# Gated triangular update followed by a top-two mixture of experts

A Trainium2 kernel in raw Bass, and a series of changes to it. Each change is traced through the code, then its result is given.

The kernel treats 128 x 128 positions of 32 channels as `G` = 8 groups of 16 columns, 512 elements per partition each, and each engine runs its own program. The tensor engine transposes, projects and contracts into PSUM banks; the scalar engine evacuates, squares and applies sigmoids; the vector engine reduces, normalises, routes and multiplies; the pool engine centres, masks, adds residuals and builds the replicated normalised input; the sync engine moves data in and out. Several buffers have two slots, chosen by group parity, and loops either unroll in Python or run as `Fori` over pairs of groups with the first turns peeled. Semaphores count upward for the whole kernel and order every exchange between engines. The helper `wait` leaves out a wait whose Python integer is 0 or less, and always emits one whose value depends on a `Fori` variable.

## The inputs

The reference program's inputs, by name, type and shape:

~~~text
x: float32 [1, 128, 128, 32]
L0_conv_Z_mask_row: float32 [1, 128, 128]
L0_conv_ln1_w: float32 [32]
L0_conv_ln1_b: float32 [32]
L0_conv_lrp_w: float32 [64, 32]
L0_conv_lrp_b: float32 [64]
L0_conv_gate_w: float32 [64, 32]
L0_conv_gate_b: float32 [64]
L0_conv_og_w: float32 [32, 32]
L0_conv_og_b: float32 [32]
L0_conv_ln2_w: float32 [32]
L0_conv_ln2_b: float32 [32]
L0_conv_op_w: float32 [32, 32]
L0_conv_out_bias: float32 [32]
L0_ffn_router_w: float32 [32, 8]
L0_ffn_router_b: float32 [8]
L0_ffn_expert_w: float32 [8, 32, 32]
L0_ffn_expert_b: float32 [8, 32]
~~~

## The kernel

This version passes the check below.

~~~python
from contextlib import ExitStack
import concourse.bass as bass
from concourse import mybir
P = 128
N = 128
C = 32
E = 8
R = P // C
F1 = 4 * C
G = 8
JG = N // G
W = JG * C
CH = JG // R
PARTS = 3
KW = R * PARTS * E
LN_C_EPS = 1e-6
LN_EPS = 1e-5
ALU = mybir.AluOpType
ACT = mybir.ActivationFunctionType
F32 = mybir.dt.float32
BF16 = mybir.dt.bfloat16
AX_X = mybir.AxisListType.X
EARLY = [("w1", R * F1), ("b1", R * F1), ("ln1_w", 1), ("ln1_b", 1), ("part", PARTS), ("ident", P),
         ("mask", N)]
LATE = [("w4", R * 2 * C), ("router", R * E), ("expert", 2 * C), ("eb", P), ("ln2_w", 1), ("ln2_b", 1),
        ("og_b", R * C), ("out_b", C), ("router_b", E), ("centre", P), ("sel", 2 * R * P), ("prio", E)]
def columns(parts):
    at, out = 0, {}
    for name, width in parts:
        out[name] = (at, width)
        at += width
    return out, at
def bass_metaformer(nc, x_k, x_i, early, late, out):
    ecol, EW = columns(EARLY)
    lcol, LW = columns(LATE)
    with ExitStack() as ctx:
        def sb(name, width, dt=F32):
            return ctx.enter_context(nc.sbuf_tensor(name, [P, width], dt))
        def sem(name):
            return ctx.enter_context(nc.semaphore(name))
        def grid(ap, inner=C):
            return ap.rearrange("p (j c) -> p j c", c=inner)
        ps = ctx.enter_context(nc.psum_tensor("ps", [P, 8, 512], F32))
        xk = sb("xk", N * C)
        xi = sb("xi", N * C)
        lr = sb("lr", 2 * C * N)
        tri = sb("tri", N * C)
        triF = sb("triF", N * C)
        x1 = xk
        x1F = lr[:, 0:N * C]
        x1c = lr[:, N * C:2 * N * C]
        early_sb = sb("early_sb", EW)
        late_sb = sb("late_sb", LW)
        ering = sb("ering", 2 * W)
        fring = sb("fring", 2 * W)
        gates = sb("gates", 4 * W)
        sq = sb("sq", 2 * W)
        stats = sb("stats", 4 * N)
        nmean, ssum, std, rstd = (stats[:, n * N:(n + 1) * N] for n in range(4))
        ones_b = sb("ones_b", P, BF16)
        ones_f = sb("ones_f", P)
        lnb = sb("lnb", P)
        w1 = sb("w1m", R * F1)
        split_a = sb("split_a", R * F1)
        split_b = sb("split_b", R * F1)
        part_b = sb("part_b", R * F1, BF16)
        bias1 = sb("bias1", R * F1, BF16)
        bias4 = sb("bias4", R * C, BF16)
        w4 = sb("w4m", R * 2 * C)
        w4in = sb("w4in", R * 2 * C)
        cb = sb("cb", C)
        rcm = sb("rcm", R * (C + E))
        ebp = sb("ebp", PARTS * P, BF16)
        selb = sb("selb", 2 * R * P, BF16)
        logit = sb("logit", N * E)
        tk = [sb(f"tk{n}", N * E) for n in range(3)]
        pair = sb("pair", 4 * N)
        w3 = sb("w3", N * PARTS * E, BF16)
        w3F = sb("w3F", N * N // R, BF16)
        xrep = sb("xrep", R * W)
        def ecp(name):
            a, w = ecol[name]
            return early_sb[:, a:a + w]
        def lcp(name):
            a, w = lcol[name]
            return late_sb[:, a:a + w]
        ident = ecp("ident")
        mask = ecp("mask")
        centre = lcp("centre")
        s_early = sem("early_loaded")
        s_late = sem("late_loaded")
        s_xk = [sem(f"xk_loaded{n}") for n in range(4)]
        s_xi = sem("xi_loaded")
        s_ones = sem("ones_ready")
        s_dve = sem("dve_step")
        s_mean = sem("mean_ready")
        s_sum = sem("sum_ready")
        s_cent = sem("centred")
        s_sq = sem("squares_ready")
        s_var = sem("variance_ready")
        s_std = sem("std_ready")
        s_lnb = sem("shift_ready")
        s_brow = sem("bias_row_ready")
        s_w1 = sem("w1_ready")
        s_xs = sem("scaled_ready")
        s_tp = sem("transposed")
        s_xT = sem("xT_ready")
        s_proj = sem("projected")
        s_gate = sem("gate_ready")
        s_gm = sem("masked_gate_ready")
        s_lr = sem("lr_ready")
        s_tri = sem("tri_bank_ready")
        s_trs = sem("tri_stored")
        s_trd = sem("tri_stored_by_vector")
        s_res = sem("residual_ready")
        s_t4 = sem("tri_transposed")
        s_f4 = sem("triF_ready")
        s_c4 = sem("tri_centred")
        s_q4 = sem("tri_squares_ready")
        s_v4 = sem("tri_sums_ready")
        s_w4 = sem("w4_ready")
        s_go = sem("gate_and_update_ready")
        s_gs = sem("out_gate_ready")
        s_u1 = sem("update_scaled")
        s_u2 = sem("update_shifted")
        s_u3 = sem("update_gated")
        s_x1 = sem("x1_ready")
        s_t5 = sem("x1_transposed")
        s_f5 = sem("x1F_ready")
        s_c5 = sem("x1_centred")
        s_q5 = sem("x1_squares_ready")
        s_l5 = sem("logits_ready")
        s_v5 = sem("x1_sums_ready")
        s_w3 = sem("expert_weights_ready")
        s_wt = sem("weights_transposed")
        s_wf = sem("w3F_ready")
        s_xh = sem("xhat_ready")
        s_rep = sem("xhat_replicated")
        s_xr = sem("xrep_ready")
        s_wb = sem("weights_spread")
        s_pr = sem("products_ready")
        s_y = sem("experts_summed")
        s_yf = sem("result_F_ready")
        s_bk = sem("result_transposed")
        s_o = sem("result_T_ready")
        s_out = [sem(f"out_stored{n}") for n in range(2)]
        s_rstd = sem("rstd_ready")
        s_diff = sem("logit_difference_ready")
        s_prob = sem("probabilities_ready")
        block = ctx.enter_context(nc.Block())
        SPREAD = [2, 3, 6, 7]
        def prod(slot, n):
            return (tri, triF)[slot][:, n * W:(n + 1) * W]
        def xhat4(slot):
            return xi[:, slot * R * W:(slot + 1) * R * W]
        yF = sq
        ident_b = sb("ident_b", P, BF16)
        def wait(eng, semaphore, value):
            if not isinstance(value, int) or value > 0:
                eng.wait_ge(semaphore, value)
        def groups(eng, body):
            body(0, 0)
            body(1, 1)
            with eng.Fori(1, G // 2) as turn:
                body(turn * 2, 0)
                body(turn * 2 + 1, 1)
        def ahead(eng, first, then):
            first(0, 0)
            first(1, 1)
            then(0, 0)
            first(2, 0)
            then(1, 1)
            with eng.Fori(1, G // 2 - 1) as turn:
                first(turn * 2 + 1, 1)
                then(turn * 2, 0)
                first(turn * 2 + 2, 0)
                then(turn * 2 + 1, 1)
            first(G - 1, 1)
            then(G - 2, 0)
            then(G - 1, 1)
        def half(slot, p):
            b = 4 * slot + 2 * p
            return ps[:, b:b + 2, :].rearrange("p b (r f) -> p (b r) f", f=F1)
        @block.sync
        def _(sp):
            sp.dma_start(early_sb[:, :], early).then_inc(s_early, 16)
            QW = N * C // 4
            for n in range(4):
                sp.dma_start(xk[:, n * QW:(n + 1) * QW], x_k[:, n * QW:(n + 1) * QW]).then_inc(s_xk[n], 16)
            sp.dma_start(late_sb[:, :], late).then_inc(s_late, 16)
            sp.dma_start(xi[:, :], x_i).then_inc(s_xi, 16)
            def store(g, slot):
                sp.wait_ge(s_o, g + 1)
                sp.dma_start(out[:, bass.ds(g * W, W)], ering[:, slot * W:(slot + 1) * W])\
                    .then_inc(s_out[slot], 16)
            groups(sp, store)
            for stored in s_out:
                sp.wait_ge(stored, 16 * G // 2)
        @block.gpsimd
        def _(pool):
            pool.memset(ones_b[:, :], 1.0).then_inc(s_ones, 1)
            pool.memset(ones_f[:, :], 1.0).then_inc(s_ones, 1)
            QJ = N // 4
            for n in range(4):
                pool.wait_ge(s_mean, n + 1)
                v = grid(xk[:, n * QJ * C:(n + 1) * QJ * C])
                m = nmean[:, n * QJ:(n + 1) * QJ].unsqueeze(2).broadcast_to([P, QJ, C])
                pool.tensor_tensor(v, v, m, ALU.add).then_inc(s_cent, 1)
            def masked(g, slot):
                for p in range(2):
                    pool.wait_ge(s_gate, 2 * g + (p + 1))
                    v = grid(gates[:, (2 * slot + p) * W:(2 * slot + p + 1) * W], 2 * C)
                    m = mask[:, bass.ds(g * JG + 8 * p, 8)].unsqueeze(2).broadcast_to([P, 8, 2 * C])
                    pool.tensor_tensor(v, v, m, ALU.mult).then_inc(s_gm, 1)
            groups(pool, masked)
            pool.wait_ge(s_xi, 16)
            pool.wait_ge(s_trs, 4)
            pool.wait_ge(s_trd, 4)
            def residual(g, slot):
                pool.tensor_tensor(xi[:, bass.ds(g * W, W)], xi[:, bass.ds(g * W, W)],
                                   tri[:, bass.ds(g * W, W)], ALU.add).then_inc(s_res, 1)
            groups(pool, residual)
            def shifted(g, slot):
                pool.wait_ge(s_u1, g + 1)
                v = grid(sq[:, slot * W:(slot + 1) * W])
                pool.tensor_tensor(v, v, cb[:, :].unsqueeze(1).broadcast_to([P, JG, C]), ALU.add)\
                    .then_inc(s_u2, 1)
            groups(pool, shifted)
            pool.wait_ge(s_rstd, 1)
            def xhat(g, slot):
                wait(pool, s_rep, 4 * g - 4)
                pool.tensor_tensor(xhat4(slot).rearrange("p (j e c) -> p j e c", e=R, c=C),
                                   grid(x1c)[:, bass.ds(g * JG, JG), :].unsqueeze(2).broadcast_to([P, JG, R, C]),
                                   rstd[:, bass.ds(g * JG, JG)].unsqueeze(2).unsqueeze(3).broadcast_to([P, JG, R, C]),
                                   ALU.mult).then_inc(s_xh, 1)
            groups(pool, xhat)
        @block.scalar
        def _(act):
            def square_quarter(n):
                act.wait_ge(s_cent, n + 1)
                act.activation(gates_q(n), xk[:, n * 1024:(n + 1) * 1024], ACT.Square).then_inc(s_sq, 1)
            def gates_q(n):
                return gates[:, (n % 2) * 1024:(n % 2 + 1) * 1024]
            for n in range(4):
                if n >= 2:
                    act.wait_ge(s_sum, n - 1)
                square_quarter(n)
            act.wait_ge(s_var, 1)
            act.activation(std, ssum, ACT.Sqrt).then_inc(s_std, 1)
            def evacuate(g, slot):
                act.wait_ge(s_tp, g + 1)
                act.activation(fring[:, slot * W:(slot + 1) * W], ps[:, 4 * slot, :], ACT.Copy).then_inc(s_xT, 1)
            def gate(g, slot):
                for p in range(2):
                    act.wait_ge(s_proj, 2 * g + (p + 1))
                    act.activation(grid(gates[:, (2 * slot + p) * W:(2 * slot + p + 1) * W], 2 * C),
                                   half(slot, p)[:, :, 0:2 * C], ACT.Sigmoid).then_inc(s_gate, 1)
            ahead(act, evacuate, gate)
            for b in range(0, 8, 2):
                act.wait_ge(s_tri, b + 1)
                act.activation(grid(tri[:, :])[:, :, 4 * b:4 * b + 4].rearrange("p j c -> p c j"),
                               ps[:, b, :].rearrange("p (c j) -> p c j", c=4), ACT.Copy).then_inc(s_trs, 1)
            def triF_copy(g, slot):
                act.wait_ge(s_t4, g + 1)
                act.activation(triF[:, bass.ds(g * W, W)], ps[:, slot, :], ACT.Copy).then_inc(s_f4, 1)
            def square4(g, slot):
                act.wait_ge(s_c4, g + 1)
                wait(act, s_v4, g - 1)
                act.activation(gates[:, slot * W:(slot + 1) * W], ps[:, 2 + slot, :], ACT.Square).then_inc(s_q4, 1)
            ahead(act, triF_copy, square4)
            act.wait_ge(s_var, 2)
            act.activation(std, ssum, ACT.Sqrt).then_inc(s_std, 1)
            def out_gate(g, slot):
                act.wait_ge(s_go, g + 1)
                wait(act, s_u3, g - 1)
                act.activation(grid(gates[:, slot * W:(slot + 1) * W]),
                               grid(ps[:, 4 + 2 * slot, :]),
                               ACT.Sigmoid).then_inc(s_gs, 1)
            groups(act, out_gate)
            def x1F_copy(g, slot):
                act.wait_ge(s_t5, g + 1)
                act.activation(x1F[:, bass.ds(g * W, W)], ps[:, slot, :], ACT.Copy).then_inc(s_f5, 1)
            def rc(slot):
                return ps[:, 2 + 2 * slot:4 + 2 * slot, 0:2 * R * (C + E)].rearrange("p b (j f) -> p b j f", f=C + E)
            def square5(g, slot):
                act.wait_ge(s_c5, g + 1)
                act.activation(x1c[:, bass.ds(g * W, W)].rearrange("p (b j c) -> p b j c", b=2, c=C),
                               rc(slot)[:, :, :, 0:C], ACT.Copy).then_inc(s_l5, 1)
                act.activation(logit[:, bass.ds(g * JG * E, JG * E)].rearrange("p (b j c) -> p b j c", b=2, c=E),
                               rc(slot)[:, :, :, C:C + E], ACT.Copy).then_inc(s_l5, 1)
                wait(act, s_v5, g - 1)
                act.activation(gates[:, (2 + slot) * W:(3 + slot) * W].rearrange("p (b j c) -> p b j c", b=2, c=C),
                               rc(slot)[:, :, :, 0:C], ACT.Square).then_inc(s_q5, 1)
            ahead(act, x1F_copy, square5)
            act.wait_ge(s_var, 3)
            act.activation(std, ssum, ACT.Sqrt).then_inc(s_std, 1)
            act.wait_ge(s_diff, 1)
            act.activation(pair[:, 2 * N:3 * N], pair[:, 0:N], ACT.Sigmoid, scale=-1.0).then_inc(s_prob, 1)
            act.activation(pair[:, 3 * N:4 * N], pair[:, 0:N], ACT.Sigmoid).then_inc(s_prob, 1)
            def w3F_copy(g, slot):
                act.wait_ge(s_wt, g + 1)
                act.activation(w3F[0:KW, bass.ds(g * W, W)], ps[0:KW, slot, 0:W // 2].bitcast(BF16),
                               ACT.Copy).then_inc(s_wf, 1)
            groups(act, w3F_copy)
            def replicate(g, slot):
                for r in range(R):
                    act.wait_ge(s_rep, 4 * g + (r + 1))
                    wait(act, s_pr, 8 * g + (2 * r - 6))
                    act.activation(xrep[:, r * W:(r + 1) * W], ps[:, r % 2, :], ACT.Copy).then_inc(s_xr, 1)
            def result(g, slot, stored):
                act.wait_ge(s_bk, g + 1)
                wait(act, s_out[slot], 16 * stored)
                act.activation(ering[:, slot * W:(slot + 1) * W], ps[:, 4 + slot, :], ACT.Copy).then_inc(s_o, 1)
            replicate(0, 0)
            replicate(1, 1)
            replicate(2, 0)
            result(0, 0, 0)
            replicate(3, 1)
            result(1, 1, 0)
            with act.Fori(2, G // 2) as turn:
                for n in range(2):
                    replicate(turn * 2 + n, n)
                    result(turn * 2 + (n - 2), n, turn - 1)
            result(G - 2, 0, G // 2 - 1)
            result(G - 1, 1, G // 2 - 1)
        @block.tensor
        def _(pe):
            pe.wait_ge(s_lnb, 1)
            pe.matmul(ps[:, 7, :], lnb[:, :], ecp("w1"), start=True, stop=True).then_inc(s_brow, 1)
            pe.wait_ge(s_w1, 1)
            def turn_x(g, slot):
                pe.wait_ge(s_xs, g + 1)
                wait(pe, s_lr, 2 * g - 2)
                for q in range(CH):
                    t = pe.transpose(ps[:, 4 * slot, q * P:(q + 1) * P],
                                     ering[:, slot * W + q * P:slot * W + (q + 1) * P], ident)
                t.then_inc(s_tp, 1)
            def project(g, slot):
                pe.wait_ge(s_xT, g + 1)
                for q in range(CH):
                    pe.matmul(ps[:, 4 * slot + q, :], fring[:, slot * W + q * P:slot * W + (q + 1) * P], w1[:, :],
                              start=True, stop=False)
                    m = pe.matmul(ps[:, 4 * slot + q, :], ones_b[:, :], bias1[:, :], start=False, stop=True)
                    if q % 2:
                        m.then_inc(s_proj, 1)
            ahead(pe, turn_x, project)
            pe.wait_ge(s_lr, 2 * G)
            for c in range(C):
                m = pe.matmul(ps[:, c // 4, (c % 4) * N:(c % 4 + 1) * N], lr[:, c * N:(c + 1) * N],
                              lr[:, (C + c) * N:(C + c + 1) * N], start=True, stop=True)
                if c % 4 == 3:
                    m.then_inc(s_tri, 1)
            def turn_tri(g):
                for q in range(CH):
                    t = pe.transpose(ps[:, g % 2, q * P:(q + 1) * P], tri[:, g * W + q * P:g * W + (q + 1) * P], ident)
                t.then_inc(s_t4, 1)
            def centre_tri(g):
                pe.wait_ge(s_f4, g + 1)
                if g >= 2:
                    pe.wait_ge(s_q4, g - 1)
                for q in range(CH):
                    m = pe.matmul(ps[:, 2 + g % 2, q * P:(q + 1) * P], triF[:, g * W + q * P:g * W + (q + 1) * P],
                                  centre, start=True, stop=True)
                m.then_inc(s_c4, 1)
            pe.wait_ge(s_trs, 4)
            pe.wait_ge(s_trd, 4)
            turn_tri(0)
            for g in range(G):
                if g + 1 < G:
                    if g >= 1:
                        pe.wait_ge(s_f4, g)
                    turn_tri(g + 1)
                centre_tri(g)
            pe.wait_ge(s_lnb, 2)
            pe.matmul(ps[:, 4, 0:R * 2 * C], lnb[:, :], lcp("w4"), start=True, stop=True).then_inc(s_brow, 1)
            pe.matmul(ps[:, 5, 0:R * 2 * C], centre, w4in[:, :], start=True, stop=True).then_inc(s_brow, 1)
            pe.matmul(ps[:, 6, 0:R * E], centre, lcp("router"), start=True, stop=True).then_inc(s_brow, 1)
            pe.wait_ge(s_w4, 1)
            def gate_update(g):
                if g >= 2:
                    pe.wait_ge(s_gs, g - 1)
                    pe.wait_ge(s_u1, g - 1)
                for q in range(CH):
                    chunk = triF[:, g * W + q * P:g * W + (q + 1) * P]
                    cols = slice(q * P, (q + 1) * P)
                    pe.matmul(ps[:, 4 + 2 * (g % 2), cols], chunk, w4[:, 0:P], start=True, stop=False)
                    pe.matmul(ps[:, 4 + 2 * (g % 2), cols], ones_b[:, :], bias4[:, :], start=False, stop=True)
                    m = pe.matmul(ps[:, 5 + 2 * (g % 2), cols], chunk, w4[:, P:2 * P], start=True, stop=True)
                m.then_inc(s_go, 1)
            for g in range(G):
                gate_update(g)
            def turn_x1(g):
                pe.wait_ge(s_x1, g + 1)
                for q in range(CH):
                    t = pe.transpose(ps[:, g % 2, q * P:(q + 1) * P], x1[:, g * W + q * P:g * W + (q + 1) * P], ident)
                t.then_inc(s_t5, 1)
            def centre_x1(g):
                pe.wait_ge(s_f5, g + 1)
                if g >= 2:
                    pe.wait_ge(s_q5, g - 1)
                elif g == 0:
                    pe.wait_ge(s_u1, G)
                    pe.wait_ge(s_gs, G)
                    pe.wait_ge(s_q4, G)
                for q in range(CH):
                    m = pe.matmul(ps[:, 2 + 2 * (g % 2) + q // 2, (q % 2) * R * (C + E):(q % 2 + 1) * R * (C + E)],
                                  x1F[:, g * W + q * P:g * W + (q + 1) * P], rcm[:, :], start=True, stop=True)
                m.then_inc(s_c5, 1)
            turn_x1(0)
            for g in range(G):
                if g + 1 < G:
                    if g >= 1:
                        pe.wait_ge(s_f5, g)
                    turn_x1(g + 1)
                centre_x1(g)
            pe.wait_ge(s_w3, 1)
            for g in range(G):
                if g >= 2:
                    pe.wait_ge(s_wf, g - 1)
                for q in range(CH):
                    n = g * CH + q
                    t = pe.transpose(ps[0:KW, g % 2, q * P // 2:(q + 1) * P // 2].bitcast(BF16),
                                     w3[:, n * KW:(n + 1) * KW], ident_b[:, :])
                t.then_inc(s_wt, 1)
            pe.wait_ge(s_wf, G)
            pe.wait_ge(s_q5, G)
            def spread(g, slot):
                pe.wait_ge(s_xh, g + 1)
                for r in range(R):
                    wait(pe, s_xr, 4 * g + (r - 1))
                    for q in range(CH):
                        at = (q * R + r) * P
                        t = pe.transpose(ps[:, r % 2, q * P:(q + 1) * P],
                                         xhat4(slot)[:, at:at + P], ident)
                    t.then_inc(s_rep, 1)
                    for h in range(2):
                        n = 2 * r + h
                        wait(pe, s_pr, 8 * g + (n - 3))
                        pe.matmul(ps[:, SPREAD[n % 4], :], selb[0:KW, (r * 2 + h) * P:(r * 2 + h + 1) * P],
                                  w3F[0:KW, bass.ds(g * W, W)], start=True, stop=True).then_inc(s_wb, 1)
            def sum_experts(g, slot):
                wait(pe, s_o, g - 1)
                for n in range(PARTS):
                    pe.matmul(ps[:, 4 + slot, :], ebp[0:KW, n * P:(n + 1) * P], w3F[0:KW, bass.ds(g * W, W)],
                              start=(n == 0), stop=False, skip_group_check=True)
                pe.wait_ge(s_pr, 8 * g + 8)
                for h in range(2):
                    for r in range(R):
                        m = pe.matmul(ps[C * r:C * r + C, 4 + slot, :], lcp("expert")[:, h * C:(h + 1) * C],
                                      prod(slot, 2 * r + h), start=False, stop=(h == 1), skip_group_check=True)
                m.then_inc(s_y, 1)
            def turn_back(g, slot):
                pe.wait_ge(s_yf, g + 1)
                for q in range(CH):
                    t = pe.transpose(ps[:, 4 + slot, q * P:(q + 1) * P],
                                     yF[:, slot * W + q * P:slot * W + (q + 1) * P], ident)
                t.then_inc(s_bk, 1)
            spread(0, 0)
            spread(1, 1)
            sum_experts(0, 0)
            spread(2, 0)
            sum_experts(1, 1)
            turn_back(0, 0)
            spread(3, 1)
            sum_experts(2, 0)
            turn_back(1, 1)
            with pe.Fori(2, G // 2) as turn:
                for n in range(2):
                    spread(turn * 2 + n, n)
                    sum_experts(turn * 2 + (n - 1), 1 - n)
                    turn_back(turn * 2 + (n - 2), n)
            sum_experts(G - 1, 1)
            turn_back(G - 2, 0)
            turn_back(G - 1, 1)
        @block.vector
        def _(dve):
            steps = [0]
            def link(ins):
                steps[0] += 1
                ins.then_inc(s_dve, 1)
                dve.wait_ge(s_dve, steps[0])
            def over(small, n, inner):
                return small.unsqueeze(2).broadcast_to([P, n, inner])
            def split_selected(value, other, part, to):
                sel = ecp("part")
                link(dve.tensor_copy(part, value))
                link(dve.tensor_scalar(other, part, sel[:, 0:1], None, ALU.mult))
                link(dve.tensor_tensor(value, value, part, ALU.subtract))
                link(dve.tensor_copy(part, value))
                link(dve.scalar_tensor_tensor(out=other, in0=part, scalar=sel[:, 1:2], in1=other,
                                              op0=ALU.mult, op1=ALU.add))
                link(dve.tensor_tensor(value, value, part, ALU.subtract))
                link(dve.tensor_copy(part, value))
                link(dve.scalar_tensor_tensor(out=to, in0=part, scalar=sel[:, 2:3], in1=other,
                                              op0=ALU.mult, op1=ALU.add))
            dve.wait_ge(s_early, 16)
            dve.wait_ge(s_ones, 2)
            dve.tensor_scalar(lnb[:, :], ones_f[:, :], ecp("ln1_b"), None, ALU.mult).then_inc(s_lnb, 1)
            link(dve.tensor_scalar(w1[:, :], ecp("w1"), ecp("ln1_w"), None, ALU.mult))
            QJ = N // 4
            for n in range(4):
                dve.wait_ge(s_xk[n], 16)
                link(dve.tensor_reduce(ssum[:, n * QJ:(n + 1) * QJ], grid(xk[:, n * QJ * C:(n + 1) * QJ * C]),
                                       AX_X, ALU.add))
                dve.tensor_scalar(nmean[:, n * QJ:(n + 1) * QJ], ssum[:, n * QJ:(n + 1) * QJ], -1.0 / C, None,
                                  ALU.mult).then_inc(s_mean, 1)
            dve.wait_ge(s_brow, 1)
            link(dve.tensor_tensor(split_a[:, :], ps[:, 7, :], ecp("b1"), ALU.add))
            split_selected(split_a[:, :], split_b[:, :], part_b[:, :], bias1[:, :])
            dve.tensor_copy(ident_b[:, :], ident).then_inc(s_w1, 1)
            for n in range(4):
                dve.wait_ge(s_sq, n + 1)
                link(dve.tensor_reduce(ssum[:, n * QJ:(n + 1) * QJ],
                                       grid(gates[:, (n % 2) * 1024:(n % 2 + 1) * 1024]), AX_X, ALU.add))
                dve.engine_nop().then_inc(s_sum, 1)
            def normaliser(scale, shift, turn):
                dve.tensor_scalar(ssum, ssum, scale, shift, ALU.mult, ALU.add).then_inc(s_var, 1)
                dve.wait_ge(s_std, turn)
                link(dve.reciprocal(rstd, std))
            normaliser((1.0 + LN_EPS) / C, LN_C_EPS * LN_EPS, 1)
            def scaled(g, slot):
                wait(dve, s_tp, g - 1)
                dve.tensor_tensor(grid(ering[:, slot * W:(slot + 1) * W]), grid(xk[:, :])[:, bass.ds(g * JG, JG), :],
                                  over(rstd[:, bass.ds(g * JG, JG)], JG, C), ALU.mult).then_inc(s_xs, 1)
            def gated(g, slot):
                for p in range(2):
                    dve.wait_ge(s_gm, 2 * g + (p + 1))
                    dve.tensor_tensor(lr[:, :].rearrange("p (f i) -> p i f", i=N)[:, bass.ds(g * JG + 8 * p, 8), :],
                                      half(slot, p)[:, :, 2 * C:4 * C],
                                      grid(gates[:, (2 * slot + p) * W:(2 * slot + p + 1) * W], 2 * C),
                                      ALU.mult).then_inc(s_lr, 1)
            ahead(dve, scaled, gated)
            dve.wait_ge(s_late, 16)
            dve.tensor_scalar(w4in[:, :], lcp("w4"), lcp("ln2_w"), None, ALU.mult)
            link(dve.tensor_scalar(lnb[:, :], ones_f[:, :], lcp("ln2_b"), None, ALU.mult))
            dve.engine_nop().then_inc(s_lnb, 1)
            link(dve.tensor_copy(split_a[:, 0:R * C], lcp("og_b")))
            split_selected(split_a[:, 0:R * C], split_b[:, 0:R * C], part_b[:, 0:R * C], bias4[:, :])
            link(dve.tensor_copy(selb[:, :], lcp("sel")))
            link(dve.tensor_copy(ebp[:, 0:P], lcp("eb")))
            link(dve.tensor_tensor(split_a[:, 0:P], lcp("eb"), ebp[:, 0:P], ALU.subtract))
            link(dve.tensor_copy(ebp[:, P:2 * P], split_a[:, 0:P]))
            link(dve.tensor_tensor(split_a[:, 0:P], split_a[:, 0:P], ebp[:, P:2 * P], ALU.subtract))
            link(dve.tensor_copy(ebp[:, 2 * P:3 * P], split_a[:, 0:P]))
            for b in range(1, 8, 2):
                dve.wait_ge(s_tri, b + 1)
                dve.tensor_copy(grid(tri[:, :])[:, :, 4 * b:4 * b + 4].rearrange("p j c -> p c j"),
                                ps[:, b, :].rearrange("p (c j) -> p c j", c=4)).then_inc(s_trd, 1)
            def sums(squares, done, at):
                def body(g, slot):
                    dve.wait_ge(squares, g + 1)
                    dve.tensor_reduce(ssum[:, bass.ds(g * JG, JG)], grid(gates[:, (at + slot) * W:(at + slot + 1) * W]),
                                      AX_X, ALU.add).then_inc(done, 1)
                return body
            groups(dve, sums(s_q4, s_v4, 0))
            dve.wait_ge(s_v4, G)
            dve.tensor_scalar(ssum, ssum, 1.0 / C, LN_EPS, ALU.mult, ALU.add).then_inc(s_var, 1)
            dve.wait_ge(s_brow, 4)
            rv = rcm[:, :].rearrange("p (r f) -> p r f", f=C + E)
            link(dve.tensor_tensor(cb[:, :], ps[:, 4, P:P + C], lcp("out_b"), ALU.add))
            link(dve.tensor_copy(w4[:, 0:P], lcp("w4")[:, 0:P]))
            link(dve.tensor_copy(w4[:, P:2 * P], ps[:, 5, P:2 * P]))
            link(dve.tensor_copy(rv[:, :, 0:C], centre.rearrange("p (r c) -> p r c", c=C)))
            dve.tensor_copy(rv[:, :, C:C + E], ps[:, 6, 0:R * E].rearrange("p (r e) -> p r e", e=E)).then_inc(s_w4, 1)
            dve.wait_ge(s_std, 2)
            link(dve.reciprocal(rstd, std))
            def update(g, slot):
                dve.wait_ge(s_go, g + 1)
                wait(dve, s_x1, g - 1)
                dve.tensor_tensor(grid(sq[:, slot * W:(slot + 1) * W]),
                                  grid(ps[:, 5 + 2 * slot, :]),
                                  over(rstd[:, bass.ds(g * JG, JG)], JG, C), ALU.mult).then_inc(s_u1, 1)
            def close(g, slot):
                dve.wait_ge(s_u2, g + 1)
                dve.wait_ge(s_gs, g + 1)
                v = sq[:, slot * W:(slot + 1) * W]
                dve.tensor_tensor(v, v, gates[:, slot * W:(slot + 1) * W], ALU.mult).then_inc(s_u3, 1)
                dve.wait_ge(s_res, g + 1)
                dve.wait_ge(s_u3, g + 1)
                dve.tensor_tensor(x1[:, bass.ds(g * W, W)], v, xi[:, bass.ds(g * W, W)], ALU.add).then_inc(s_x1, 1)
            ahead(dve, update, close)
            groups(dve, sums(s_q5, s_v5, 2))
            dve.wait_ge(s_v5, G)
            normaliser(1.0 / C, LN_EPS, 3)
            dve.engine_nop().then_inc(s_rstd, 1)
            dve.wait_ge(s_l5, 2 * G)
            lg, first, rest, second = (grid(t[:, :], E) for t in (logit, *tk))
            prio = lcp("prio").unsqueeze(1).broadcast_to([P, N, E])
            best, gap = pair[:, N:2 * N], pair[:, 0:N]
            p1, p2 = pair[:, 2 * N:3 * N], pair[:, 3 * N:4 * N]
            top = ssum
            link(dve.tensor_tensor(lg, lg, over(rstd, N, E), ALU.mult))
            link(dve.tensor_tensor(lg, lg, lcp("router_b").unsqueeze(1).broadcast_to([P, N, E]), ALU.add))
            def one_hot(values, largest, to):
                link(dve.tensor_reduce(largest, values, AX_X, ALU.max))
                link(dve.tensor_tensor(to, values, over(largest, N, E), ALU.is_equal))
                link(dve.tensor_tensor(to, to, prio, ALU.mult))
                link(dve.tensor_reduce(top, to, AX_X, ALU.max))
                link(dve.tensor_tensor(to, to, over(top, N, E), ALU.is_equal))
            one_hot(lg, best, first)
            link(dve.scalar_tensor_tensor(out=tk[1][:, :], in0=tk[0][:, :], scalar=-1e30, in1=logit[:, :],
                                          op0=ALU.mult, op1=ALU.add))
            one_hot(rest, gap, second)
            link(dve.tensor_tensor(gap, gap, best, ALU.subtract))
            dve.engine_nop().then_inc(s_diff, 1)
            dve.wait_ge(s_prob, 2)
            link(dve.tensor_tensor(first, first, over(p1, N, E), ALU.mult))
            link(dve.tensor_tensor(second, second, over(p2, N, E), ALU.mult))
            link(dve.tensor_tensor(first, first, second, ALU.add))
            w3v = w3[:, :].rearrange("p (j n e) -> p j n e", n=PARTS, e=E)
            link(dve.tensor_copy(w3v[:, :, 0, :], first))
            link(dve.tensor_tensor(first, first, w3v[:, :, 0, :], ALU.subtract))
            link(dve.tensor_copy(w3v[:, :, 1, :], first))
            link(dve.tensor_tensor(first, first, w3v[:, :, 1, :], ALU.subtract))
            dve.tensor_copy(w3v[:, :, 2, :], first).then_inc(s_w3, 1)
            def products(g, slot):
                wait(dve, s_y, g - 1)
                for r in range(R):
                    dve.wait_ge(s_xr, 4 * g + (r + 1))
                    for h in range(2):
                        n = 2 * r + h
                        dve.wait_ge(s_wb, 8 * g + (n + 1))
                        dve.tensor_tensor(prod(slot, n), ps[:, SPREAD[n % 4], :], xrep[:, r * W:(r + 1) * W],
                                          ALU.mult).then_inc(s_pr, 1)
            def add_x1(g, slot):
                dve.wait_ge(s_y, g + 1)
                wait(dve, s_bk, g - 1)
                dve.tensor_tensor(yF[:, slot * W:(slot + 1) * W], ps[:, 4 + slot, :],
                                  x1F[:, bass.ds(g * W, W)], ALU.add).then_inc(s_yf, 1)
            ahead(dve, products, add_x1)
_OUT = ((1, N, N, C), "float32")
def kernel(**inputs):
    import numpy as _np
    import concourse.bacc as _bacc
    from concourse import mybir as _mybir
    from concourse.bass_utils import run_bass_kernel_spmd as _run
    a = {k.replace("L0_conv_", "").replace("L0_ffn_", ""): _np.asarray(v) for k, v in inputs.items()}
    f32 = a["x"].dtype
    def blocks(m):
        out = _np.zeros((R, m.shape[0], R, m.shape[1]), f32)
        for r in range(R):
            out[r, :, r, :] = m
        return out.reshape(R * m.shape[0], R * m.shape[1])
    def rows(v, times=1):
        return _np.tile(v, times)[None, :].repeat(P, axis=0)
    def column(v):
        return _np.tile(v, R)[:, None]
    ident = _np.eye(P, dtype=f32)
    centre = blocks(_np.eye(C, dtype=f32) - _np.full((C, C), 1.0 / C, f32))
    part = _np.eye(P, PARTS, dtype=f32)
    sel = _np.zeros((R, PARTS, E, R, 2, R, C), f32)
    for r in range(R):
        for e in range(E):
            sel[r, :, e, r, e // R, e % R, :] = 1.0
    sel = _np.concatenate([sel.reshape(KW, -1), _np.zeros((P - KW, 2 * R * P), f32)])
    prio = rows(_np.arange(E, 0, -1).astype(f32))
    eb = _np.zeros((R, PARTS, E, R, C), f32)
    for r in range(R):
        eb[r, :, :, r, :] = a["expert_b"][None]
    eb = _np.concatenate([eb.reshape(KW, P), _np.zeros((P - KW, P), f32)])
    fields = {
        "w1": blocks(_np.concatenate([a["gate_w"].T, a["lrp_w"].T], axis=1)),
        "b1": rows(_np.concatenate([a["gate_b"], a["lrp_b"]]), R),
        "ln1_w": column(a["ln1_w"]), "ln1_b": column(a["ln1_b"]), "part": part, "ident": ident,
        "mask": a["Z_mask_row"][0].T,
        "w4": _np.concatenate([blocks(a["og_w"].T), blocks(a["op_w"].T)], axis=1),
        "router": blocks(a["router_w"]),
        "expert": a["expert_w"].reshape(2, R * C, C).transpose(1, 0, 2).reshape(P, 2 * C),
        "eb": eb, "ln2_w": column(a["ln2_w"]), "ln2_b": column(a["ln2_b"]),
        "og_b": rows(a["og_b"], R), "out_b": rows(a["out_bias"]), "router_b": rows(a["router_b"]),
        "centre": centre, "sel": sel, "prio": prio,
    }
    x = a["x"][0]
    arrays = {
        "in_x_k": _np.ascontiguousarray(x.transpose(1, 0, 2)).reshape(N, N * C),
        "in_x_i": _np.ascontiguousarray(x).reshape(N, N * C),
        "in_early": _np.ascontiguousarray(_np.concatenate([fields[n] for n, _ in EARLY], axis=1)),
        "in_late": _np.ascontiguousarray(_np.concatenate([fields[n] for n, _ in LATE], axis=1)),
    }
    nc = _bacc.Bacc("TRN2", target_bir_lowering=False, num_devices=1)
    args = [nc.dram_tensor(n, v.shape, _mybir.dt.from_np(v.dtype), kind="ExternalInput").ap()
            for n, v in arrays.items()]
    out = nc.dram_tensor("out_0", (N, N * C), _mybir.dt.from_np(_np.dtype(_OUT[1])), kind="ExternalOutput").ap()
    bass_metaformer(nc, *args, out)
    r = _run(nc, [arrays], core_ids=[0])
    return r.results[0]["out_0"].reshape(_OUT[0])
~~~

## The check

Each version is built for the chip and then run in the instruction-level simulator with its race detector on. The run must end, and the outputs must be finite and agree with the reference within bounds. A version can fail by a data race (a PSUM bank conflict among them), a semaphore race, a deadlock, NaN or inf, wrong values, a read of memory that it has not written, or a refusal by the build. The simulator fills memory that was never written with NaN and refuses most reads of bytes that still belong to an earlier tile.

## Change 1, to the kernel above

~~~diff
--- before.py
+++ after.py
@@ -313,11 +313,7 @@
                 act.activation(ering[:, slot * W:(slot + 1) * W], ps[:, 4 + slot, :], ACT.Copy).then_inc(s_o, 1)
             replicate(0, 0)
             replicate(1, 1)
-            replicate(2, 0)
-            result(0, 0, 0)
-            replicate(3, 1)
-            result(1, 1, 0)
-            with act.Fori(2, G // 2) as turn:
+            with act.Fori(1, G // 2) as turn:
                 for n in range(2):
                     replicate(turn * 2 + n, n)
                     result(turn * 2 + (n - 2), n, turn - 1)
@@ -458,13 +454,7 @@
             spread(0, 0)
             spread(1, 1)
             sum_experts(0, 0)
-            spread(2, 0)
-            sum_experts(1, 1)
-            turn_back(0, 0)
-            spread(3, 1)
-            sum_experts(2, 0)
-            turn_back(1, 1)
-            with pe.Fori(2, G // 2) as turn:
+            with pe.Fori(1, G // 2) as turn:
                 for n in range(2):
                     spread(turn * 2 + n, n)
                     sum_experts(turn * 2 + (n - 1), 1 - n)
~~~

The change drops the peeled second turn of the expert stage on the scalar and tensor engines and starts both `Fori` loops at 1. Two things are to be checked: whether the waits on `s_out` and `s_o` whose loop-computed value is 0 at turn 1 let the engine pass, and whether turn 1 issues the same `replicate`, `result`, `spread`, `sum_experts` and `turn_back` calls in the removed order.

`G // 2` is 4, so both loops now run turns 1, 2 and 3. The helper tests `if not isinstance(value, int) or value > 0:`, so a loop-computed value always emits a wait. At turn 1 `result` receives `turn - 1` and waits for `s_out[slot]` at 16 * 0 = 0. `sum_experts(turn * 2 + (n - 1), 1 - n)` with n = 0 is group 1 and waits for `s_o` at 0. A count is never below 0, so both waits are met on arrival, exactly where the peeled integers emitted none.

With turn = 1 the scalar engine issues `replicate(2, 0)`, `result(0, 0, 0)`, `replicate(3, 1)`, `result(1, 1, 0)`. The tensor engine issues spread of group 2, `sum_experts` of 1, `turn_back` of 0, then spread of 3, `sum_experts` of 2, `turn_back` of 1. Slots n and `1 - n` give the removed arguments in the removed order.

The one positive wait on `s_out` or `s_o` at turn 1, `s_o` at 1 before group 2's sums, is met by `result` of group 0, which follows `replicate` of group 2 and needs `s_bk` at 1 from the `turn_back` issued earlier. Turns 2 and 3 are untouched, so the sequence is complete and ordered.

Verdict: it passes the check.

Result: the version passed the check.

## Change 2, on top of change 1

~~~diff
--- before.py
+++ after.py
@@ -536,13 +536,13 @@
                 dve.wait_ge(s_tri, b + 1)
                 dve.tensor_copy(grid(tri[:, :])[:, :, 4 * b:4 * b + 4].rearrange("p j c -> p c j"),
                                 ps[:, b, :].rearrange("p (c j) -> p c j", c=4)).then_inc(s_trd, 1)
-            def sums(squares, done, at):
+            def sums(squares, done):
                 def body(g, slot):
                     dve.wait_ge(squares, g + 1)
-                    dve.tensor_reduce(ssum[:, bass.ds(g * JG, JG)], grid(gates[:, (at + slot) * W:(at + slot + 1) * W]),
+                    dve.tensor_reduce(ssum[:, bass.ds(g * JG, JG)], grid(gates[:, slot * W:(slot + 1) * W]),
                                       AX_X, ALU.add).then_inc(done, 1)
                 return body
-            groups(dve, sums(s_q4, s_v4, 0))
+            groups(dve, sums(s_q4, s_v4))
             dve.wait_ge(s_v4, G)
             dve.tensor_scalar(ssum, ssum, 1.0 / C, LN_EPS, ALU.mult, ALU.add).then_inc(s_var, 1)
             dve.wait_ge(s_brow, 4)
@@ -569,7 +569,7 @@
                 dve.wait_ge(s_u3, g + 1)
                 dve.tensor_tensor(x1[:, bass.ds(g * W, W)], v, xi[:, bass.ds(g * W, W)], ALU.add).then_inc(s_x1, 1)
             ahead(dve, update, close)
-            groups(dve, sums(s_q5, s_v5, 2))
+            groups(dve, sums(s_q5, s_v5))
             dve.wait_ge(s_v5, G)
             normaliser(1.0 / C, LN_EPS, 3)
             dve.engine_nop().then_inc(s_rstd, 1)
~~~

The change removes the `at` offset from `sums`, so both of its uses reduce `gates` at `slot * W`. Two things are to be checked: whether the `gates` columns that each `sums` body reads are those that `square4` or `square5` filled before `s_q4` or `s_q5` rose, and whether the waits on `s_v4` and `s_v5` keep each square's columns unwritten until they are reduced.

`square4` writes `gates[:, slot * W:(slot + 1) * W]`, columns 0 to 1023 over two slots, and `sums(s_q4, s_v4)` reads those same columns. `square5` writes `gates[:, (2 + slot) * W:(3 + slot) * W]`, columns 1024 to 2047, before raising `s_q5`. `sums(s_q5, s_v5)` now reads columns 0 to 1023 there as well. Their last writer is `out_gate`, so slot 0 holds the sigmoids of group 6 and slot 1 those of group 7.

In the first use `wait(act, s_v4, g - 1)` holds group g until group g - 2 is reduced, which keeps the slot intact. In the second, `wait(act, s_v5, g - 1)` counts reductions of other columns, so none of these squares is ever reduced, and those of the first six groups are overwritten. No race arises: `close` has already waited for `s_gs` at 8 before these reductions.

All eight groups of `ssum` therefore hold sums of 32 output gates taken from groups 6 and 7. `normaliser(1.0 / C, LN_EPS, 3)` turns them into `rstd`, which scales the router logits and `xhat`. The values stay finite, but the normalisation, the routing and the expert outputs are wrong.

Verdict: it gives wrong values.

Result: the version gave wrong values.

~~~text
output 0 (1, 128, 128, 32): relative error 9.690e-01 (under 2e-2 is asked for); farthest at (0, 103, 103, 15): 67.4478530883789 for 10.95414924621582
~~~

## Change 3, on top of change 1

~~~diff
--- before.py
+++ after.py
@@ -313,7 +313,11 @@
                 act.activation(ering[:, slot * W:(slot + 1) * W], ps[:, 4 + slot, :], ACT.Copy).then_inc(s_o, 1)
             replicate(0, 0)
             replicate(1, 1)
-            with act.Fori(1, G // 2) as turn:
+            replicate(2, 0)
+            result(0, 0, 0)
+            replicate(3, 1)
+            result(1, 1, 0)
+            with act.Fori(2, G // 2) as turn:
                 for n in range(2):
                     replicate(turn * 2 + n, n)
                     result(turn * 2 + (n - 2), n, turn - 1)
~~~

The change peels the second turn of the `replicate` and `result` sequence out of the scalar engine's loop, which then starts at 2, while the tensor engine's loop still starts at 1. Two things are to be checked: whether the scalar engine's calls keep an order that the tensor engine's waits on `s_xr` and `s_o` can meet, and whether each `result` waits for the right `s_out` count before writing `ering`.

The scalar engine now issues `replicate(2, 0)`, `result(0, 0, 0)`, `replicate(3, 1)`, `result(1, 1, 0)` before its loop, which runs turns 2 and 3. The tensor engine's turn 1 issues spread 2, sums 1, `turn_back` 0, spread 3, sums 2, `turn_back` 1. Within spread 2, `wait(pe, s_xr, 4 * g + (r - 1))` rises to 10, and `replicate(2, 0)` takes `s_xr` from 8 to 12, so it feeds that spread. `result(0, 0, 0)` needs `s_bk` at 1, from `turn_back` 0, and raises `s_o` to 1, which sums 2 awaits. `replicate(3, 1)` then serves spread 3, and `result(1, 1, 0)` needs `s_bk` at 2. No call waits for one that stands behind it on the other engine.

The peeled results pass `stored` as the integer 0, so no wait is emitted for the first output of either slot, when no store has read `ering`. Loop turns 2 and 3 pass 1 and 2, asking for 16 and 32; the last two calls pass 3, asking for 48. Each store adds 16 to its slot's semaphore, so before group g is written, every earlier store of its slot is complete.

Verdict: it passes the check.

Result: the version passed the check.

## Change 4, on top of change 1

~~~diff
--- before.py
+++ after.py
@@ -229,9 +229,8 @@
             pool.wait_ge(s_rstd, 1)
             def xhat(g, slot):
                 wait(pool, s_rep, 4 * g - 4)
-                pool.tensor_tensor(xhat4(slot).rearrange("p (j e c) -> p j e c", e=R, c=C),
-                                   grid(x1c)[:, bass.ds(g * JG, JG), :].unsqueeze(2).broadcast_to([P, JG, R, C]),
-                                   rstd[:, bass.ds(g * JG, JG)].unsqueeze(2).unsqueeze(3).broadcast_to([P, JG, R, C]),
+                pool.tensor_tensor(grid(fring[:, slot * W:(slot + 1) * W]), grid(x1c)[:, bass.ds(g * JG, JG), :],
+                                   rstd[:, bass.ds(g * JG, JG)].unsqueeze(2).broadcast_to([P, JG, C]),
                                    ALU.mult).then_inc(s_xh, 1)
             groups(pool, xhat)
         @block.scalar
~~~

The change makes `xhat` write one unreplicated product per group into `fring` in place of the R-fold replicated product in `xi`. Two things are to be checked: whether the wait on `s_rep` keeps `xhat` from overwriting a `fring` slot still to be read, and whether the transposes in `spread` read the buffer and layout that `xhat` has written when `s_xh` rises.

`spread` raises `s_rep` once per `r`, four times per group, and `wait(pool, s_rep, 4 * g - 4)` asks for 4 at group 2, so a slot is refilled only after group g - 2 has been transposed. The earlier readers of `fring` are the `project` matmuls. Pool reaches `xhat` after `s_rstd`, which the vector engine raises once all eight `s_q5` squares are in, and those squares follow `centre_x1` matmuls issued after `project`. Matmuls complete in program order, as the Trainium skill's page on TensorE states, so no `fring` slot is overwritten early.

`spread` still transposes `xhat4(slot)[:, at:at + P]`, and `xhat4` returns `xi[:, slot * R * W:(slot + 1) * R * W]`. The last writer of `xi` is now `residual`, which left the input plus `tri` there. When `s_xh` rises, the product is in `fring`, which nothing reads again.

Each 128-column chunk should hold four copies of one position's 32 normalised channels. It holds four different positions of the uncentred, unscaled residual, and all even groups reuse columns 0 to 2047, all odd groups 2048 to 4095. The data is written and ordered, but `products` multiplies the wrong operand, so the expert sums are wrong.

Verdict: it gives wrong values.

Result: the version gave wrong values.

~~~text
output 0 (1, 128, 128, 32): relative error 7.069e-01 (under 2e-2 is asked for); farthest at (0, 105, 122, 27): -36.8814582824707 for -0.4161391258239746
~~~
